# A change to a kernel

A Trainium2 kernel in raw Bass. Each change is traced through the code before it is run; then its result is given, and at the end why.

## The inputs

From the reference program:

~~~python
kernel_name = 'mk_conv_preact_d2_conv_nchw16_c7ac28'
_drawn_inputs = setup_inputs
def setup_inputs(seed: int = 0):
    np.random.seed(seed)
    _w = jnp.asarray
    def _rec_inputs():
        import jax
        import jax.numpy as jnp
        _gk = jax.random.key(seed)
        x = -0.000125 + 0.9999 * jax.random.normal(jax.random.fold_in(_gk, 1), (8, 16, 512, 512), jnp.float32)
        return x
    x = _rec_inputs()
    def _L0_conv_setup():
        import jax, jax.numpy as jnp
        import numpy as np
        from jax import lax
        K = 3
        P = 1
        _CONV_PAD = K - 1 - P
        def _rconv(a, w):
            return lax.conv_general_dilated(a, w, window_strides=(1, 1), padding=[(_CONV_PAD, _CONV_PAD), (_CONV_PAD, _CONV_PAD)], dimension_numbers=('NCHW', 'OIHW', 'NCHW'))
        key = jax.random.key(seed)
        k1, k2, k3, k4, k5 = jax.random.split(key, 5)
        N, C_IN, C_OUT, H, W = (8, 16, 16, 512, 512)
        x = jax.random.normal(k1, (N, C_IN, H, W), dtype=jnp.float32)
        scale = 1.0 / np.sqrt(C_IN * K * K)
        w_real = jax.random.normal(k2, (C_IN, C_OUT, K, K), dtype=jnp.float32) * scale
        w_imag = jax.random.normal(k3, (C_IN, C_OUT, K, K), dtype=jnp.float32) * scale
        b_real = jax.random.normal(k4, (C_OUT,), dtype=jnp.float32) * scale
        b_imag = jax.random.normal(k5, (C_OUT,), dtype=jnp.float32) * scale
        return {'x': x, 'w_real': w_real, 'w_imag': w_imag, 'b_real': b_real, 'b_imag': b_imag}
    _L0_conv_all = _L0_conv_setup()
    _L0_conv_in = {k: v for k, v in _L0_conv_all.items() if k in ('w_real', 'w_imag', 'b_real', 'b_imag', )}
    del _L0_conv_all
    def _L1_conv_setup():
        import jax, jax.numpy as jnp
        import numpy as np
        from jax import lax
        KERNEL_SIZE = 15
        def _mean_filter(x, k):
            B, C, H, W = x.shape
            pad = k // 2
            kh = jnp.ones((1, 1, k, 1), x.dtype) / k
            kw = jnp.ones((1, 1, 1, k), x.dtype) / k
            xr = x.reshape(B * C, 1, H, W)
            y = lax.conv_general_dilated(xr, kh, (1, 1), [(pad, pad), (0, 0)])
            y = lax.conv_general_dilated(y, kw, (1, 1), [(0, 0), (pad, pad)])
            return y.reshape(B, C, H, W)
        key = jax.random.key(seed)
        x = jax.random.normal(key, (8, 16, 512, 512), dtype=jnp.float32)
        return {'x': x}
    _L1_conv_all = _L1_conv_setup()
    _L1_conv_in = {k: v for k, v in _L1_conv_all.items() if k in ()}
    del _L1_conv_all
    return {
        "x": x,
        "L0_conv_w_real": _L0_conv_in["w_real"],
        "L0_conv_w_imag": _L0_conv_in["w_imag"],
        "L0_conv_b_real": _L0_conv_in["b_real"],
        "L0_conv_b_imag": _L0_conv_in["b_imag"],
    }
def setup_inputs(seed=0):
    import zlib
    import numpy as np
    out = dict(_drawn_inputs(seed))
    spreads = {}
    factors = {'L0_conv_b_real': 200.0, 'L0_conv_b_imag': 200.0}
    for name, (base, spread) in spreads.items():
        noise = np.random.default_rng([zlib.crc32(name.encode()), seed]).standard_normal(out[name].shape)
        drawn = base * np.exp(spread * noise) if base else spread * noise
        out[name] = jnp.asarray(drawn.astype(out[name].dtype))
    for name, factor in factors.items():
        out[name] = (out[name] * factor).astype(out[name].dtype)
    return out
~~~

## The kernel

This version passes the check below. Parts that the changes do not touch are left out, as marked.

~~~python
import itertools
from contextlib import ExitStack
import numpy as np
import concourse.bass as bass
from concourse import mybir
F32 = mybir.dt.float32
F16 = mybir.dt.float16
ALU = mybir.AluOpType
ACT = mybir.ActivationFunctionType
P = 128
B, C, H, W = 8, 16, 512, 512
HB = P // C
HL = HB // 2
HP = P // 2
T = H // HB
# ... lines 16 to 20 left out
R = K // 2
# ... lines 22 to 30 left out
PRIMED = 1
# ... lines 32 to 38 left out
NG = 4
# ... lines 40 to 112 left out
def build(nc, x, w_real, w_imag, b_real, b_imag, tab, bd_dram, out):
    x_v = x.rearrange("b c (s hl t) w -> b s c hl (t w)", s=2, hl=HL)
    out_v = out.rearrange("b c (s hl t) w -> b s c hl (t w)", s=2, hl=HL)
    with ExitStack() as ctx:
        def sb(name, shape, dt=F32):
            return ctx.enter_context(nc.sbuf_tensor(name, shape, dt))
        def sem(name):
            return ctx.enter_context(nc.semaphore(name))
        img = sb("img", [P, T, W])
        tb = {n: sb(n, list(tab[n].shape), tab[n].dtype) for n in TABLES if n not in IN_DRAM}
        vmat = sb("vmat", [NV, 12, NV], F16)
        cosw, sinw = tb["cosw"][:, :, QUARTER:], tb["cosw"][:, :, 0:HALF]
        arena = sb("arena", [P, 12 * W])
# ... lines 126 to 135 left out
        ob_all = sb("ob_all", [P, NS * 2 * W])
        ob = [ob_all[:, s * 2 * W:(s + 1) * 2 * W].rearrange("p (r w) -> p r w", r=2) for s in range(NS)]
        term_row = [[ob[s][:, i, :].rearrange("p (a j) -> p a j", a=2) for i in range(2)] for s in range(2)]
        q_row = [ob[2][:, s, :].rearrange("p (a j) -> p a j", a=2) for s in range(2)]
        stage = [ob_all[:, s * 3 * W:(s + 1) * 3 * W].bitcast(F16) for s in range(2)]
        assert GROUP_T * REC <= 6 * W
        vbase, vrow, vterm = q_row[0], q_row[1], term_row[0]
        hv = [sb(f"hv{l}", [NV, 2, HZ], F16) for l in range(2)]
        bd_all = sb("bd_all", [P, NG, REC], F16)
        bd = [bd_all[:, s].rearrange("p (j m) -> p j m", j=12) for s in range(NG)]
        flat_bd = bd_all[:].rearrange("p s r -> p (s r)").bitcast(F32)
        turn_mat = {n: flat_bd[:, i * P:(i + 1) * P]
                    for i, n in enumerate(("ident", "neg_ident", "neg_prev", "next_"))}
        uvw = [flat_bd[:, W + i * 12 * C:W + (i + 1) * 12 * C].rearrange("p (j c) -> p j c", j=12)
               for i in range(2)]
        wrap_mat = [sb(f"wrap_mat{s}", [P, P], F16) for s in range(NG)]
        wrap_row = sb("wrap_row", [P, W], F16)
        wrap_high = sb("wrap_high", [P, W], F16)
        block_mat = sb("block_mat", [P, 9, P])
        kappa = sb("kappa", [P, 3, T, 2])
# ... lines 156 to 161 stand in the diff
        mean_row = sb("mean_row", [P, C])
        edge = sb("edge", [P, 8])
        stat = sb("stat", [P, T, 6])
        parity_mean = stat[:, :, 1:6:3]
        sc = sb("sc", [P, 28])
        xt_ps = ctx.enter_context(nc.psum_tensor("xt_ps", [P, 8, P], F16))
        h_ps = ctx.enter_context(nc.psum_tensor("h_ps", [P, 2, W], F32))
        p0_own = [ctx.enter_context(nc.psum_tensor(f"p0_{i}", [P, W], F32)) for i in range(3)]
        p0 = [p0_own[0][:], h_ps[:, 1], p0_own[1][:], p0_own[2][:]]
        p1 = ctx.enter_context(nc.psum_tensor("p1", [P, W], F32))
        p2 = ctx.enter_context(nc.psum_tensor("p2", [P, W], F32))
        uv_ps, c_ps = p0[2], p0[3]
        c_tab = c_ps[:, P:4 * P].rearrange("p (i t a) -> p i t a", i=3, a=2)
        turned_ps = [h_ps[:, s, :].rearrange("p (k m) -> p k m", k=NQ) for s in range(2)]
        tab_in, w_in, zeroed = sem("tab_in"), sem("w_in"), sem("zeroed")
        setup_chain, setup_done = sem("setup_chain"), sem("setup_done")
        vmat_spaced, vmat_in = sem("vmat_spaced"), sem("vmat_in")
# ... lines 179 to 184 left out
        vg_done, vxt_made, vxt_kept, vh_made, vh_kept = (sem("vg_done"), sem("vxt_made"), sem("vxt_kept"),
                                                         sem("vh_made"), sem("vh_kept"))
        v_mixed, v_rows, v_stacked, v_high, v_wrap = (sem("v_mixed"), sem("v_rows"), sem("v_stacked"),
                                                      sem("v_high"), sem("v_wrap"))
        v_means, v_meant, kappa_made, c_made, c_kept = (sem("v_means"), sem("v_meant"), sem("kappa_made"),
                                                        sem("c_made"), sem("c_kept"))
        known_made = sem("known_made")
        vg_split, vh_split = sem("vg_split"), sem("vh_split")
        bd_made = sem("bd_made")
        bd_stored = [sem(f"bd_stored{s}") for s in range(2)]
        bd_in = [sem(f"bd_in{s}") for s in range(NG)]
        g_done, g_split, xt_made, xt_kept, h_made, h_kept, h_split = (
            sem("g_done"), sem("g_split"), sem("xt_made"), sem("xt_kept"), sem("h_made"), sem("h_kept"),
            sem("h_split"))
        p1_half, p2_half, p0_half = sem("p1_half"), sem("p2_half"), sem("p0_half")
        mix_step = sem("mix_step")
# ... lines 201 to 208 stand in the diff
        moved, presummed, head_ready, tail_ready = sem("moved"), sem("presummed"), sem("head_ready"), sem("tail_ready")
        head_chain, tail_chain = sem("head_chain"), sem("tail_chain")
        mats_ready, mean_made, mean_spread = sem("mats_ready"), sem("mean_made"), sem("mean_spread")
        mean_kept, bordered = sem("mean_kept"), sem("bordered")
        turned, high_done, low_done, banded = sem("turned"), sem("high_done"), sem("low_done"), sem("banded")
        row_kept = sem("row_kept")
        row_out = sem("row_out")
        stored = [sem(f"stored{s}") for s in range(NS)]
        flat = img[:, T - SCRATCH:T, :].rearrange("p t w -> p (t w)")
        raw = [flat[:, i * 144:(i + 1) * 144].rearrange("p (o a b) -> p o a b", o=C, a=3) for i in range(2)]
        vraw = [flat[:, (2 + i) * 144:(3 + i) * 144].rearrange("p (o a b) -> p o a b", o=C, a=3)
                for i in range(2)]
        aa = flat[:, 576:864].rearrange("p (r f o b) -> p r f o b", r=2, f=3, o=C)
        base = flat[:, 864:1152].rearrange("p (f j o) -> p f j o", f=3, j=6)
        spaced = flat[:, 1152:1152 + 6 * NV].rearrange("p (j m) -> p j m", j=6)
        spaced16 = flat[:, 1440:1440 + 6 * NV].bitcast(F16).rearrange("p (j m) -> p j m", j=12)
# ... lines 225 to 235 left out
        def row_matrices(engine, link, room, terms):
            scr, full = room
            for j in terms:
# ... lines 239 to 243 left out
                link(engine.tensor_tensor(full, scr, part(0), ALU.add))
                link(engine.tensor_tensor(scr, part(2), trig(1), ALU.mult))
                link(engine.tensor_tensor(full, scr, full, ALU.add))
# ... lines 247 to 250 left out
        def _(sp):
            for n in TABLES:
                if n not in IN_DRAM:
                    sp.dma_start(tb[n][:], tab[n]).then_inc(tab_in, 16)
            sp.wait_ge(zeroed, 1)
            for i, wr in enumerate((w_real, w_imag)):
                w_flat = wr.rearrange("i o a b -> i (o a b)")
                for k in range(2):
                    sp.dma_start(flat[k * HP:(k + 1) * HP, i * 144:(i + 1) * 144],
                                 w_flat.unsqueeze(1).broadcast_to([C, HL, 144])).then_inc(w_in, 16)
                for k in range(3):
                    sp.dma_start(flat[32 * k:32 * k + C, (2 + i) * 144:(3 + i) * 144], w_flat).then_inc(w_in, 16)
            for i, br in enumerate((b_real, b_imag)):
                sp.dma_start(sc[0:HP:HL, 20 + i:21 + i], br.rearrange("(c o) -> c o", o=1)).then_inc(w_in, 16)
            def load(b, k):
                for i in range(2):
                    sp.dma_start(img[i * HP:(i + 1) * HP, k * CHUNK:(k + 1) * CHUNK, :].rearrange("p t w -> p (t w)"),
                                 x_v[b, i, :, :, k * CHUNK * W:(k + 1) * CHUNK * W]).then_inc(loaded[k], 16)
            def store(b, j, s):
                sp.wait_ge(row_out, PRIMED + b * T + j * 2 + 2)
                for i in range(2):
                    sp.dma_start(out_v[b, i, :, :, j * (2 * W):(j + 1) * (2 * W)],
# ... lines 273 to 275 left out
            sp.wait_ge(vmat_spaced, 1)
            for k in range(3):
                sp.dma_start(vmat[k * C:(k + 1) * C, :, :].rearrange("p j m -> p (j m)"),
                             spaced16[32 * k:32 * k + C, :, :].rearrange("p j m -> p (j m)")).then_inc(vmat_in, 16)
            sp.wait_ge(vmat_in, 48)
            sp.wait_ge(setup_done, 1)
            for k in range(NCH - SCRATCH // CHUNK, NCH):
                load(0, k)
            for g in range(T // GROUP_T):
                sp.wait_ge(bd_made, g + 1)
                sp.dma_start(bd_dram[g * GROUP_T:(g + 1) * GROUP_T].rearrange("t p r -> p t r"),
                             stage[g % 2][:, 0:GROUP_T * REC].rearrange("p (t r) -> p t r", t=GROUP_T)
                             ).then_inc(bd_stored[g % 2], 16)
            for s in range(2):
                sp.wait_ge(bd_stored[s], 8 * (T // GROUP_T))
            sp.dma_start(tail, tab["hilbert_kernel"]).then_inc(bias_in, 16)
            def matrices(b):
                def fetch(t, s):
                    sp.dma_start(bd_all[:, s], bd_dram[t]).then_inc(bd_in[s], 16)
                    sp.dma_start(wrap_mat[s][:], tab["wrap_h16"][t]).then_inc(bd_in[s], 16)
                sp.wait_ge(uv_summed, PRIMED + (b + 1) * NCH)
                for t in range(NG):
# ... lines 298 to 304 stand in the diff
                if last < T - K:
                    sp.wait_ge(moved, b * NDIFF + last + 1)
                elif last <= T - R - 2:
                    sp.wait_ge(turned, b * T + last + R + 2)
                else:
                    sp.wait_ge(row_out, PRIMED + b * T + last + 1)
                load(b + 1, k)
            with sp.Fori(0, B - 1) as b:
                matrices(b)
                for j in range(T // 2):
                    store(b, j, j % NS)
                    if j == 4:
                        sp.wait_ge(turned, b * T + 1)
                        sp.dma_start(tail, tab["hilbert_kernel"]).then_inc(bias_in, 16)
                    k = (j - 5) // 2
                    if j >= 5 and j % 2 == 1 and k <= NCH - 3:
                        refill(b, k)
# ... lines 322 to 327 left out
            for s in range(NS):
                sp.wait_ge(stored[s], PRIMED + 32 * B * USES[s])
        @block.tensor
        def _(pe):
            mm = nc.tensor.matmul
            pe.wait_ge(tab_in, 16 * len(tb))
            def group_mean(n):
                pe.wait_ge(s_mean, n)
                mm(c_ps[:, 16:17], tb["group_mean"][:], sc[:, 0:1], start=True, stop=True).then_inc(s_gmean, 1)
            def group_variance(n):
                pe.wait_ge(s_dev, n)
                mm(c_ps[:, 17:18], tb["group_mean"][:], sc[:, 3:4], start=True, stop=True).then_inc(s_gvar, 1)
# ... lines 340 to 347 left out
            def hilbert(dst, cols, rows=P):
                for a in range(2):
                    for half in range(2):
                        k = 2 * (1 - a) + half
                        for i, (lx, lt) in enumerate(((0, 0), (0, 1), (1, 0))):
                            m = mm(dst(a), xT[:, 4 * lx + k, 0:rows], tb["hilbert16"][:, lt, k, 0:cols],
                                   start=(half == 0 and i == 0), stop=(half == 1 and i == 2))
                return m
            def product(dst, mat, j, parts, start, stop):
                for i, (lm, lp) in enumerate(((0, 0), (0, 1), (1, 0))):
                    m = mm(dst, mat(6 * lm + j), parts(lp), start=start and i == 0, stop=stop and i == 2)
                return m
            def edge_terms(mat, rows):
                def add(c0, c1, j, z, first, last):
                    for i, (lm, lp) in enumerate(((0, 0), (0, 1), (1, 0))):
                        m = mm(c_ps[0:rows, c0:c1], mat(6 * lm + j), z(lp), start=first and i == 0,
                               stop=last and i == 2, skip_group_check=True)
# ... lines 365 to 369 left out
                add(0, 4, 3, opp(0), True, False)
                add(2, 6, 5, opp(2), False, False)
                add(2, 4, 2, same(2), False, False)
                return add(2, 4, 4, same(4), False, True)
            def sum_row(b, k, s, r, row, start=False, stop=False):
# ... lines 375 to 378 left out
                m = mm(uv_ps[0:NV, :], w, img[:, row, :], start=start, stop=stop)
# ... lines 380 to 385 left out
            def front_turn(n, s):
                pe.wait_ge(g_split, PRIMED + n + 1)
                pe.wait_ge(xt_kept, PRIMED + n)
                turn(gp[s]).then_inc(xt_made, 1)
            def front_hilbert(n):
                pe.wait_ge(xt_kept, PRIMED + n + 1)
                pe.wait_ge(h_split, PRIMED + n)
                hilbert(lambda a: h_ps[:, 0, a * HALF:(a + 1) * HALF], HALF).then_inc(h_made, 1)
            def layer0(b):
                pe.wait_ge(s_scale, b * 2 + 1)
                mm(c_ps[0:NV, 18:20], tb["to_virtual"][:], sc[:, 8:10], start=True, stop=True).then_inc(s_vsum, 1)
                pe.wait_ge(kappa_made, b + 1)
                for i in range(3):
                    for f in range(3):
                        m = mm(c_tab[:, i], block_mat[:, 3 * i + f, :], kappa[:, f], start=(f == 0), stop=(f == 2))
# ... lines 401 to 409 left out
                pe.wait_ge(xt_kept, PRIMED + b * T + 1)
# ... lines 411 to 415 left out
                for pt, jg, jh in ((p1[:], 2, 3), (p2[:], 4, 5), (p0[0], 0, 1)):
# ... lines 417 to 421 left out
                def front(i, s, first):
                    n = b * T + i * NG + s
                    if first * NG + s + 1 < T:
                        front_hilbert(n + 1)
                    if first * NG + s + 2 < T:
                        front_turn(n + 2, (s + 2) % NG)
                def mix(i, s, first):
                    n = b * T + i * NG + s
                    def low(h, j):
                        return bd[s][h * HP:(h + 1) * HP, j, :]
                    def g_part(h, l):
                        return gp[s][h * HP:(h + 1) * HP, l, :]
                    def h_part(h, l):
                        return hp[s % 2][h * HP:(h + 1) * HP, l]
                    def half_terms(bank, j, i3, half, opens, closes):
                        lm, lp = ((0, 0), (0, 1), (1, 0))[i3]
                        for own in (True, False):
                            out_half = half if own else 1 - half
                            m = mm(bank[out_half * HP:(out_half + 1) * HP, :],
                                   low(half, 6 * lm + (j if own else j + 1)),
                                   (g_part if own else h_part)(half, lp),
                                   start=opens and i3 == 0, stop=closes and i3 == 2, skip_group_check=True)
# ... lines 444 to 487 stand in the diff
                pe.wait_ge(v_means, b + 1)
                for j in range(3):
                    m = mm(c_ps[:, 40 + 2 * j:42 + 2 * j], tb["from_virtual"][:, j, :], vmean[:], start=True, stop=True)
                m.then_inc(v_meant, 1)
                mix(0, 0, 0)
                for s in range(1, NG):
                    front(0, s, 0)
                    if s == NG - 1:
                        pe.wait_ge(known_made, b + 1)
                    mix(0, s, 0)
                with pe.Fori(1, T // NG - 1) as i:
                    for s in range(NG):
                        front(i, s, 1)
                        mix(i, s, 1)
                for s in range(NG):
                    front(T // NG - 1, s, T // NG - 1)
# ... lines 504 to 506 left out
            def layer1(b, follow):
                def turn_row(u, *terms):
                    for k in range(NQ):
                        for i, (mat, row) in enumerate(terms):
                            m = mm(turned_ps[u % 2][:, k, :], row[:, k * P:(k + 1) * P], mat,
# ... lines 512 to 526 left out
                def box_row(u):
                    pe.wait_ge(low_done, b * T + u + 1)
                    pe.wait_ge(row_out, PRIMED + b * T + u)
                    for k in range(NQ):
                        lo, hi = max(k * P - R, 0), min(k * P + P + R, W)
                        for l in range(2):
                            m = mm(p0[0][:, lo:hi], parts[u % 2][:, l, k, :],
                                   tb["band16"][:, lo - k * P + R:hi - k * P + R],
                                   start=(u == 0 and k == 0 and l == 0),
                                   stop=(u == T - 1 and k == NQ - 1 and l == 1), skip_group_check=True)
# ... lines 537 to 541 left out
                mm(c_ps[:, 24:24 + C], sc[:, 24:25].broadcast_to([P, P]), mean_in[:], start=True, stop=True).then_inc(mean_spread, 1)
# ... lines 543 to 564 left out
            with pe.Fori(0, B - 1) as b:
                layer0(b)
                layer1(b, True)
            layer0(B - 1)
            layer1(B - 1, False)
        @block.scalar
        def _(act):
            def copy(out_, in_):
                return nc.scalar.activation(out_, in_, ACT.Identity)
            def deviation(n):
                act.wait_ge(s_var, n)
                nc.scalar.activation(sc[:, 5:6], sc[:, 4:5], ACT.Sqrt).then_inc(s_sd, 1)
            act.wait_ge(setup_done, 1)
            with act.Fori(0, B) as b:
                deviation(b * 2 + 1)
                act.wait_ge(s_scale, b * 2 + 1)
                act.wait_ge(row_out, PRIMED + b * T)
# ... lines 582 to 588 stand in the diff
                    nc.scalar.activation(halves(g32), row, ACT.Identity,
                                         bias=sc[:, 9:10], scale=sc[:, 8:9]).then_inc(g_done, 1)
                def keep_turned(n):
                    act.wait_ge(xt_made, n + 1)
                    act.wait_ge(h_made, PRIMED + n)
                    nc.scalar.activation(xT.rearrange("p k (s m) -> p k s m", s=2)[:, :, ::-1, :],
                                         xt_ps[:].rearrange("p k (s m) -> p k s m", s=2),
                                         ACT.Identity).then_inc(xt_kept, 1)
# ... lines 597 to 603 stand in the diff
                    act.wait_ge(half_made, n + 1)
                    for a in range(2):
                        row = img[:, t, a:W:2]
                        ins = nc.scalar.activation(row, row, ACT.Identity, bias=half_row[:, s, a:a + 1])
                    ins.then_inc(x1_whole, 1)
                normalise(0, 0, 0)
                act.wait_ge(s_vscale, b + 1)
                act.wait_ge(uv_summed, PRIMED + (b + 1) * NCH)
                for dst in (halves(gp[3][0:NV, 0, :]), vbase[0:NV]):
                    ins = nc.scalar.activation(dst, parity(uv_ps[0:NV, :]), ACT.Identity,
                                               bias=sc[0:NV, 13:14], scale=sc[0:NV, 12:13])
                ins.then_inc(vg_done, 1)
                act.wait_ge(vxt_made, b + 1)
                copy(xT[:, :, 0:NV], xt_ps[:, :, 0:NV]).then_inc(vxt_kept, 1)
                normalise(0, 1, 0)
                act.wait_ge(vh_made, b + 1)
                nc.scalar.activation(hv[0][:, :, 0:HALF + NZ], h_ps[0:NV, :, 0:HALF + NZ],
# ... lines 621 to 625 left out
                def slot(i, s, first):
                    n = b * T + i * NG + s
                    t = first * NG + s
# ... lines 629 to 632 left out
                    if t + 1 < T:
                        keep_hilbert(n + 1, (s + 1) % NG, first + (s + 1) // NG)
                    if t + 2 < T:
                        keep_turned(n + 2)
                    if t == 0:
                        act.wait_ge(v_stacked, b + 1)
                        nc.scalar.activation(wrap_high[:], p0[2], ACT.Identity, scale=sc[:, 27:28]).then_inc(v_high, 1)
# ... lines 640 to 666 left out
                scaled(turn_mat["ident"], tb["ident"][:], sc[:, 10:11]).then_inc(mats_ready, 1)
                scaled(turn_mat["neg_prev"], tb["prev"][:], sc[:, 17:18]).then_inc(mats_ready, 1)
                high_part(0)
                scaled(turn_mat["next_"], tb["next_"][:], sc[:, 10:11]).then_inc(mats_ready, 1)
                scaled(turn_mat["neg_ident"], tb["ident"][:], sc[:, 17:18]).then_inc(mats_ready, 1)
                for u in range(1, T):
                    high_part(u)
                    if u <= R:
                        copy(kept_row[u - 1], img[:, u - 1, :]).then_inc(row_kept, 1)
        @block.vector
        def _(dve):
            V = nc.vector
            count = [0]
            def link(ins, s=setup_chain):
                count[0] += 1
                ins.then_inc(s, 1)
                dve.wait_ge(s, count[0])
# ... lines 684 to 689 stand in the diff
            dve.wait_ge(tab_in, 16 * len(tb))
            dve.wait_ge(w_in, 16 * (2 * (2 + 3) + 2))
            V.tensor_reduce(sc[:, 0:1], flat[:, 0:2 * 144], mybir.AxisListType.X, ALU.max,
                            apply_absolute_value=True).then_inc(max_w, 1)
            dve.wait_ge(max_all, 1)
            link(V.tensor_scalar(sc[:, 2:3], sc[:, 1:2], 1e-30, None, ALU.max))
            link(V.tensor_scalar(unscale, sc[:, 2:3], 1.0 / (MAT_SCALE * ROW_SCALE), None, ALU.mult))
            link(V.reciprocal(sc[:, 3:4], sc[:, 2:3]))
            link(V.tensor_scalar(flat[:, 0:4 * 144], flat[:, 0:4 * 144], sc[:, 3:4], MAT_SCALE, ALU.mult, ALU.mult))
            link(V.tensor_scalar(tb["cosw"][:], tb["cosw"][:], unscale, None, ALU.mult))
            link(V.tensor_scalar(sc[:, 26:27], sc[:, 3:4], MAT_SCALE * ROW_SCALE / WRAP_SCALE, None, ALU.mult))
            link(V.tensor_tensor(sc[:, 27:28], sc[:, 26:27], tb["low_rows"][:], ALU.mult))
            wr, wi = raw
            link(V.tensor_copy(aa[:, 0, 0], wr[:, :, 1]))
            link(V.tensor_copy(aa[:, 1, 0], wi[:, :, 1]))
            link(V.tensor_tensor(aa[:, 0, 1], wr[:, :, 0], wr[:, :, 2], ALU.add))
            link(V.tensor_tensor(aa[:, 1, 1], wi[:, :, 0], wi[:, :, 2], ALU.add))
# ... lines 707 to 709 left out
            def combine(dst, re, im, sr, si):
# ... lines 711 to 718 left out
                pair(2, re, ALU.add, sr)
                pair(3, im, ALU.add, -si)
# ... lines 721 to 723 left out
            dve.sem_inc(base_ready, 1)
# ... lines 725 to 738 left out
            for primed in (t1_done, t2_done, t_added, q_done, x1_done, g_split, xt_kept, h_made, h_split, p0_ready,
                           row_out, *stored):
                dve.sem_inc(primed, PRIMED)
            def count_row(b, t):
                if t % CHUNK == 0:
                    dve.wait_ge(loaded[t // CHUNK], b * 32 + 32)
                V.bn_stats(stat[:, t, :], img[:, t, :]).then_inc(rows_counted, 1)
# ... lines 746 to 762 left out
            def statistics(n, b):
# ... lines 764 to 768 left out
                V.bn_aggr(sc[:, 0:2], stat[:].rearrange("p t s -> p (t s)")).then_inc(s_mean, 1)
# ... lines 770 to 773 left out
                V.scalar_tensor_tensor(sc[:, 3:4], sc[:, 2:3], sc[:, 2:3], sc[:, 1:2],
                                       ALU.mult, ALU.add).then_inc(s_dev, 1)
                dve.wait_ge(s_gvar, n)
                V.tensor_scalar(sc[:, 4:5], c_ps[:, 17:18], EPS, None, ALU.add).then_inc(s_var, 1)
# ... lines 778 to 781 left out
                lk(V.tensor_scalar(sc[:, 11:12], sc[:, 11:12], -0.5, 1.5, ALU.mult, ALU.add))
# ... lines 783 to 792 left out
            def layer0(b):
# ... lines 794 to 800 left out
                for s in range(NS):
                    dve.wait_ge(stored[s], PRIMED + b * (32 * USES[s]))
# ... lines 803 to 809 left out
                lk(V.tensor_scalar(kappa[:, 0], parity_mean, sc[:, 8:9], sc[:, 9:10], ALU.mult, ALU.add))
# ... lines 811 to 819 left out
                lk(V.scalar_tensor_tensor(known[:], c_tab[:, 2], unscale, parity_mean, ALU.mult, ALU.add))
                V.scalar_tensor_tensor(known[:, 0, 0:1], bcol[:, 0:1], 1.0 / HALF, known[:, 0, 0:1],
                                       ALU.mult, ALU.add).then_inc(c_kept, 1)
# ... lines 823 to 826 left out
                V.tensor_tensor(img[:, 0, 0:1], img[:, 0, 0:1], bcol[:, 0:1], ALU.add).then_inc(bias_added, 1)
                dve.wait_ge(bias_added, 2 * b + 1)
                dve.wait_ge(bias_in, 16 * b + 16)
                V.scalar_tensor_tensor(img[:, 0, :], tail[:], bcol[:, 1:2], img[:, 0, :],
                                       ALU.mult, ALU.add).then_inc(bias_added, 1)
# ... lines 832 to 834 left out
                for dst, pt, cc, wave in ((t1, p1, 4, cosw), (t2, p2, 0, sinw)):
                    for a in range(2):
                        ins = V.scalar_tensor_tensor(dst[0:NV, a, :], pt[0:NV, a * HALF:(a + 1) * HALF],
                                                     edge[0:NV, cc + a:cc + a + 1], wave[0:NV, a, :],
                                                     ALU.add, ALU.mult)
                lk(ins)
                lk(V.tensor_tensor(t1[0:NV], t1[0:NV], t2[0:NV], ALU.add))
                for a in range(2):
                    ins = V.tensor_scalar(vbase[0:NV, a, :], p0[0][0:NV, a * HALF:(a + 1) * HALF],
                                          edge[0:NV, 2 + a:3 + a], unscale[0:NV], ALU.add, ALU.mult)
                lk(ins)
                V.tensor_tensor(vrow[0:NV], vbase[0:NV], t1[0:NV], ALU.add).then_inc(v_rows, 1)
                dve.wait_ge(v_rows, b + 1)
                lk(V.tensor_reduce(vmean[:], vrow[0:NV], mybir.AxisListType.X, ALU.add))
# ... lines 849 to 855 left out
                V.scalar_tensor_tensor(wrap_row[:], p0[2], sc[:, 26:27], wrap_high[:],
                                       ALU.mult, ALU.subtract).then_inc(v_wrap, 1)
# ... lines 858 to 860 left out
                for f in range(2):
                    for a in range(2):
                        ins = V.scalar_tensor_tensor(known[:, :, a], tb["trig_h"][:, f], vwrap[:, 1 + f, a:a + 1],
                                                     known[:, :, a], ALU.mult, ALU.add)
                    lk(ins)
                for a in range(2):
                    ins = V.tensor_scalar(known[:, :, a], known[:, :, a], vwrap[:, 0, a:a + 1], 0.5, ALU.add, ALU.mult)
                ins.then_inc(known_made, 1)
                dve.wait_ge(known_made, b + 1)
                def wave_terms(n, t, s, first):
                    t1, t2 = term_row[s % 2]
                    if first * NG + s > 1:
                        dve.wait_ge(t_added, PRIMED + n - 1)
                    dve.wait_ge(p1_ready, n + 1)
                    for a in range(2):
                        ins = V.scalar_tensor_tensor(t1[:, a, :], p1[:, a * HALF:(a + 1) * HALF],
                                                     bias_c[:, 1, t, 1 - a:2 - a], cosw[:, a, :],
                                                     ALU.subtract, ALU.mult)
                    ins.then_inc(t1_done, 1)
                    dve.wait_ge(p2_ready, n + 1)
                    for a in range(2):
                        ins = V.scalar_tensor_tensor(t2[:, a, :], p2[:, a * HALF:(a + 1) * HALF],
                                                     bias_c[:, 0, t, 1 - a:2 - a], sinw[:, a, :],
                                                     ALU.add, ALU.mult)
                    ins.then_inc(t2_done, 1)
                def finish_row(n, t, s, first):
                    dve.wait_ge(q_done, PRIMED + n + 1)
                    dve.wait_ge(p0_ready, PRIMED + n + 1)
                    V.scalar_tensor_tensor(parity(img[:, t, :]), halves(p0[s]), unscale, q_row[s % 2],
# ... lines 890 to 900 stand in the diff
                    if t >= 1:
                        wave_terms(n - 1, i * NG + s - 1, (s - 1) % NG, first - (s < 1))
                    if t + 1 < T:
                        low_hilbert(n + 1, (s + 1) % NG)
                    if t >= 2:
                        finish_row(n - 2, i * NG + s - 2, (s - 2) % NG, first - (s < 2))
                for s in range(NG):
                    slot(0, s, 0)
                for s in range(NG):
                    slot(1, s, 1)
                with dve.Fori(2, T // NG - 1) as i:
                    for s in range(NG):
                        slot(i, s, 2)
                for s in range(NG):
                    slot(T // NG - 1, s, T // NG - 1)
# ... lines 916 to 922 stand in the diff
                assert links[0] == LINKS, links[0]
            def layer1(b, follow):
                def low_part(u):
                    dve.wait_ge(high_done, b * T + u + 1)
                    V.tensor_tensor(parts[u % 2][:, 1], turned_ps[u % 2], parts[u % 2][:, 0],
                                    ALU.subtract).then_inc(low_done, 1)
                def border(u):
                    dve.wait_ge(turned, b * T + u + 1)
                    first, op = (0, ALU.add) if u <= R else (HP + HL - 1, ALU.subtract)
                    edge_cols = turned_ps[u % 2][:, :, first:first + HP - HL + 1:HL]
                    V.tensor_tensor(edge_cols, edge_cols, mean_row[:].unsqueeze(1).broadcast_to([P, NQ, C]),
                                    op).then_inc(bordered, 1)
                def add_box(u):
                    j = u // 2
                    if u % 2 == 0:
                        dve.wait_ge(stored[j % NS], PRIMED + 32 * (b * USES[j % NS] + j // NS))
                    dve.wait_ge(banded, b * T + u + 1)
                    V.scalar_tensor_tensor(ob[j % NS][:, u % 2, :], p0[0], 1.0 / (K * K * BOX_SCALE), img[:, u, :],
                                           ALU.mult, ALU.add).then_inc(row_out, 1)
                dve.wait_ge(presummed, b * 2 + 2)
                dve.wait_ge(s_scale, b * 2 + 2)
                V.tensor_scalar(tail, tail, sc[:, 10:11], sc[:, 23:24], ALU.mult, ALU.add).then_inc(tail_ready, 1)
# ... lines 945 to 966 left out
        def _(pool):
            G = nc.gpsimd
            pool.wait_ge(max_w, 1)
            G.partition_all_reduce(sc[:, 1:2], sc[:, 0:1], P, bass.bass_isa.ReduceOp.max).then_inc(max_all, 1)
            pool.wait_ge(tab_in, 16 * len(tb))
            def sum_weights(b, k):
                pool.wait_ge(uv_summed, PRIMED + b * NCH + max(k - 1, 0))
                rows = tb["virt_h"][:, k * CHUNK:(k + 1) * CHUNK, :].rearrange("p t j -> p (t j)")
                G.tensor_tensor(uvw[k % 2][:, :, 0:C], rows.unsqueeze(2).broadcast_to([P, 12, C]),
# ... lines 976 to 984 left out
            row_matrices(G, link, scratch_g, range(4, 6))
            pool.wait_ge(setup_done, 1)
            def layer0(b):
                def split_g(n, s):
                    pool.wait_ge(g_done, n + 1)
                    G.tensor_tensor(gp[s][:, 1, :], g32, gp[s][:, 0, :], ALU.subtract).then_inc(g_split, 1)
                def add_terms(n, t, s, first):
                    q = q_row[s % 2]
                    if first * NG + s > 1:
                        pool.wait_ge(x1_done, PRIMED + n - 1)
                    pool.wait_ge(t2_done, PRIMED + n + 1)
                    G.tensor_tensor(q, term_row[s % 2][0], term_row[s % 2][1], ALU.add).then_inc(t_added, 1)
                    pool.wait_ge(t_added, PRIMED + n + 1)
                    G.tensor_tensor(q, q, parity(img[:, t, :]), ALU.add).then_inc(q_done, 1)
                def presum(n, t):
                    total, links = (head, head_chain) if t <= R else (tail, tail_chain)
                    at_r, start = (t, 0) if t <= R else (t - (T - R), T - R)
                    pool.wait_ge(x1_whole, n + 1)
                    if at_r == 0:
                        return
                    rows = R if t <= R else R - 1
                    if at_r == 1:
                        ins = G.tensor_tensor(total, img[:, start, :], img[:, t, :], ALU.add)
                    else:
# ... lines 1009 to 1014 stand in the diff
                    if t + 3 < T:
# ... lines 1016 to 1021 stand in the diff
                pool.wait_ge(bias_added, 2 * b + 2)
                for t in range(1, 3):
                    split_g(b * T + t, t)
                for t in range(R + 5):
                    slot(t // NG, t % NG, t // NG, sum_t=t - 4 if t >= 4 else None)
                assert (R + 5) % NG == 0
                with pool.Fori((R + 5) // NG, T // NG - 1) as i:
                    for s in range(NG):
                        slot(i, s, 2)
# ... lines 1031 to 1036 stand in the diff
                def difference(u):
                    if u >= R + 3:
                        pool.wait_ge(turned, b * T + u - 1)
                    G.tensor_tensor(diff[u % 2], img[:, u + R, :], img[:, u - R - 1, :],
                                    ALU.subtract).then_inc(moved, 1)
                pool.wait_ge(s_scale, b * 2 + 2)
                for u in range(R + 1, T - R):
                    difference(u)
                    if follow and u >= LAG - 1 and (u - (LAG - 1)) % CHUNK == 0:
                        sum_weights(b + 1, (u - (LAG - 1)) // CHUNK)
                if follow:
                    for k in range((T - R - LAG) // CHUNK + 1, NCH):
                        sum_weights(b + 1, k)
            for k in range(made[0], NCH):
                sum_weights(0, k)
            with pool.Fori(0, B - 1) as b:
                layer0(b)
# ... lines 1054 to 1075 left out
~~~

## The check

Each version is built for the chip and then run in the instruction-level simulator with its race detector on. The run must end, and the outputs must be finite and agree with the reference within bounds. A version can fail by a data race, a semaphore race, a deadlock, NaN or inf, wrong values, a read of memory that it has not written, or a refusal by the build. The simulator fills memory that was never written with NaN and refuses most reads of bytes that still belong to an earlier tile. The race detector takes semaphore waits and drains, with what follows from them, as order. Queue order serves between TensorE's matmuls and transposes, except in the row-tile case below; on another engine it does not order a compute instruction's write after an earlier compute instruction's read, whatever the distance. It also counts as data races, when nothing orders them, two engines on one PSUM bank and 32-partition quadrant, reads included; two matmuls from different row tiles of one tiling mode into one bank and quadrant; and two Pool instructions in which different Q7 cores both read or both write the same 16 partitions, the cores being counted from each operand's start partition. A wait on an engine's compute instruction covers its earlier compute instructions. Most reads of SBUF or PSUM bytes last written under another tensor's name are refused, padding included.

## Change 1, to the kernel above

~~~diff
--- before.py
+++ after.py
@@ -156,6 +156,7 @@
         bias_c = sb("bias_c", [P, 2, T, 2])
         known = sb("known", [P, T, 2])
         half_row = sb("half_row", [P, NG, 2])
+        minus_half = sb("minus_half", [P, 2])
         vmean = sb("vmean", [NV, 2])
         vwrap = sb("vwrap", [P, 3, 2])
         mean_in = sb("mean_in", [P, C])
@@ -201,8 +202,9 @@
         p1_ready, p2_ready, p0_ready = sem("p1_ready"), sem("p2_ready"), sem("p0_ready")
         t1_done, t2_done, t_added, q_done, x1_done = (sem("t1_done"), sem("t2_done"), sem("t_added"), sem("q_done"),
                                                       sem("x1_done"))
-        x1_counted, half_made, x1_whole, stat_fixed = (sem("x1_counted"), sem("half_made"), sem("x1_whole"),
-                                                       sem("stat_fixed"))
+        x1_counted, half_scaled, half_made, x1_whole, stat_fixed = (sem("x1_counted"), sem("half_scaled"),
+                                                                    sem("half_made"), sem("x1_whole"),
+                                                                    sem("stat_fixed"))
         bias_in, bias_added = sem("bias_in"), sem("bias_added")
         base_ready, pool_matrices = sem("base_ready"), sem("pool_matrices")
         max_w, max_all = sem("max_w"), sem("max_all")
@@ -298,7 +300,7 @@
                     fetch(t, t)
                 with sp.Fori(1, T // NG) as i:
                     for s in range(NG):
-                        sp.wait_ge(p0_ready, b * T + i * NG + (PRIMED + s - NG + 1))
+                        sp.wait_ge(p2_ready, b * T + i * NG + (s - NG + 1))
                         fetch(i * NG + s, s)
             def refill(b, k):
                 last = (k + 1) * CHUNK - 1
@@ -444,44 +446,45 @@
                         return m
                     pe.wait_ge(bd_in[s], 32 * (b * (T // NG) + i + 1))
                     pe.wait_ge(h_split, PRIMED + n + 1)
-                    pe.wait_ge(t1_done, PRIMED + n)
-                    pe.sem_inc(mix_step, 1)
-                    first_half = [(p1[:], 2)] * 3 + [(p0[s], 0)] * 3 + [(p2[:], 4)] * 3
+                    if first == 0 and s == 0:
+                        pe.wait_ge(v_wrap, b + 1)
+                    if first > 0:
+                        pe.wait_ge(x1_done, PRIMED + n - (NG - 1))
+                    mm(p0[s], wrap_mat[s][:], wrap_row[:], start=True, stop=False, skip_group_check=True)
+                    first_half = [(p0[s], 0)] * 3 + [(p2[:], 4)] * 3 + [(p1[:], 2)] * 3
                     for r in range(10):
                         if r == 1:
+                            pe.wait_ge(t1_done, PRIMED + n)
+                            pe.sem_inc(mix_step, 1)
+                        if r == 3:
                             pe.wait_ge(t2_done, PRIMED + n)
-                            pe.sem_inc(mix_step, 1)
-                        if r == 3 and first > 0:
-                            pe.wait_ge(x1_done, PRIMED + n - (NG - 1))
                             pe.sem_inc(mix_step, 1)
                         if r < 9:
                             bank, j = first_half[r]
                             if r == 6:
-                                pe.wait_ge(p2_half, n + 1)
+                                pe.wait_ge(p1_half, n + 1)
                                 pe.sem_inc(mix_step, 1)
-                            m = half_terms(bank, j, r % 3, 0, r < 6, r >= 6)
+                            m = half_terms(bank, j, r % 3, 0, 3 <= r < 6, r >= 6)
                             if r == 2:
-                                m.then_inc(p1_half, 1)
+                                m.then_inc(p0_half, 1)
                             if r == 5:
-                                m.then_inc(p0_half, 1)
+                                m.then_inc(p2_half, 1)
                             if r == 8:
-                                m.then_inc(p2_ready, 1)
+                                m.then_inc(p1_ready, 1)
                         if r >= 1:
                             bank, j = first_half[(r + 5) % 9]
                             if r == 4:
-                                pe.wait_ge(p1_half, n + 1)
+                                pe.wait_ge(p0_half, n + 1)
                                 pe.sem_inc(mix_step, 1)
                             if r == 7:
-                                pe.wait_ge(p0_half, n + 1)
+                                pe.wait_ge(p2_half, n + 1)
                                 pe.sem_inc(mix_step, 1)
                             m = half_terms(bank, j, (r - 1) % 3, 1, r <= 3, r > 3)
                             if r == 3:
-                                m.then_inc(p2_half, 1)
+                                m.then_inc(p1_half, 1)
                             if r == 6:
-                                m.then_inc(p1_ready, 1)
-                    if first == 0 and s == 0:
-                        pe.wait_ge(v_wrap, b + 1)
-                    mm(p0[s], wrap_mat[s][:], wrap_row[:], start=False, stop=True, skip_group_check=True).then_inc(p0_ready, 1)
+                                m.then_inc(p0_ready, 1)
+                    m.then_inc(p2_ready, 1)
                 front(0, 0, 0)
                 pe.wait_ge(v_rows, b + 1)
                 mm(p0[2], tb["stack_virtual"][:], vrow[0:NV, :, :], start=True, stop=True).then_inc(v_stacked, 1)
@@ -582,7 +585,7 @@
                 def normalise(i, s, first=1):
                     n = b * T + i * NG + s
                     if first > 0:
-                        act.wait_ge(p0_ready, PRIMED + n - (NG - 1))
+                        act.wait_ge(p2_ready, n - (NG - 1))
                     row = parity(img[:, i * NG + s, :])
                     act.wait_ge(g_split, PRIMED + n)
                     nc.scalar.activation(halves(gp[s][:, 0, :]), row, ACT.Identity, bias=sc[:, 9:10], scale=sc[:, 8:9])
@@ -597,7 +600,7 @@
                 def keep_hilbert(n, s, first=1):
                     act.wait_ge(h_made, PRIMED + n + 1)
                     if first * NG + s > 1:
-                        act.wait_ge(p0_ready, PRIMED + n - 1)
+                        act.wait_ge(p2_ready, n - 1)
                     nc.scalar.activation(hp[s % 2][:, 0], halves(h_ps[:, 0]), ACT.Identity,
                                          scale=1.0 / TAB_SCALE).then_inc(h_kept, 1)
                 def add_half_row(n, t, s):
@@ -684,6 +687,7 @@
             dve.sem_inc(uv_summed, PRIMED)
             V.memset(sc[:, 0:24], 0.0)
             V.memset(sc[:, 24:25], 1.0 / HB)
+            V.memset(minus_half[:], -0.5)
             V.memset(flat[:, 0:4 * 144], 0.0)
             V.memset(spaced, 0.0).then_inc(zeroed, 1)
             dve.wait_ge(zeroed, 1)
@@ -890,11 +894,6 @@
                                            ALU.mult, ALU.add).then_inc(x1_done, 1)
                     dve.wait_ge(x1_done, PRIMED + n + 1)
                     V.bn_stats(stat[:, t, :], img[:, t, :]).then_inc(x1_counted, 1)
-                    if first * NG + s >= NG:
-                        dve.wait_ge(x1_whole, n - (NG - 1))
-                    dve.wait_ge(x1_counted, n + 1)
-                    V.scalar_tensor_tensor(half_row[:, s, :], stat[:, t, 1:6:3], -0.5, known[:, t, :],
-                                           ALU.mult, ALU.add).then_inc(half_made, 1)
                 def slot(i, s, first):
                     n = b * T + i * NG + s
                     t = first * NG + s
@@ -916,7 +915,8 @@
                 wave_terms(b * T + T - 1, T - 1, (T - 1) % NG, T // NG)
                 for t in (T - 2, T - 1):
                     finish_row(b * T + t, t, t % NG, T // NG)
-                dve.wait_ge(half_made, (b + 1) * T)
+                dve.wait_ge(x1_counted, (b + 1) * T)
+                dve.wait_ge(half_scaled, (b + 1) * T)
                 V.scalar_tensor_tensor(parity_mean, parity_mean, 0.5, known[:], ALU.mult, ALU.add).then_inc(stat_fixed, 1)
                 dve.wait_ge(stat_fixed, b + 1)
                 statistics(b * 2 + 2, b)
@@ -1009,6 +1009,14 @@
                         pool.wait_ge(links, b * (rows - 1) + at_r - 1)
                         ins = G.tensor_tensor(total, total, img[:, t, :], ALU.add)
                     ins.then_inc(links if at_r < rows else presummed, 1)
+                def mean_half(n, t, s, first):
+                    if first * NG + s >= NG:
+                        pool.wait_ge(x1_whole, n - (NG - 1))
+                    pool.wait_ge(x1_counted, n + 1)
+                    G.tensor_tensor(half_row[:, s, :], stat[:, t, 1:6:3], minus_half[:], ALU.mult).then_inc(half_scaled, 1)
+                    pool.wait_ge(half_scaled, n + 1)
+                    G.tensor_tensor(half_row[:, s, :], half_row[:, s, :], known[:, t, :],
+                                    ALU.add).then_inc(half_made, 1)
                 def slot(i, s, first, sum_t=None):
                     n = b * T + i * NG + s
                     t = first * NG + s
@@ -1016,6 +1024,8 @@
                         split_g(n + 3, (s + 3) % NG)
                     if t >= 1:
                         add_terms(n - 1, i * NG + s - 1, (s - 1) % NG, first - (s < 1))
+                    if t >= 3:
+                        mean_half(n - 3, i * NG + s - 3, (s + 1) % NG, first - (s < 3))
                     if sum_t is not None:
                         presum(b * T + sum_t, sum_t)
                 split_g(b * T, 0)
@@ -1031,6 +1041,8 @@
                 for t in range(T - NG, T):
                     slot(t // NG, t % NG, t // NG, sum_t=t - 4 if t - 4 >= T - R else None)
                 add_terms(b * T + T - 1, T - 1, (T - 1) % NG, T // NG)
+                for t in range(T - 3, T):
+                    mean_half(b * T + t, t, t % NG, T // NG)
                 for t in range(T - 4, T):
                     presum(b * T + t, t)
             def layer1(b, follow):
~~~

### Trace

1. The hunks in order.
 - New SBUF tile `minus_half` [P,2], 8 bytes per partition.
 - New semaphore `half_scaled`.
 - SP `fetch` waits on `p2_ready` without PRIMED instead of `p0_ready`.
 - PE `mix`: the wrap matmul moves first with start=True. Bank order becomes p0, p2, p1 for half 0 and p1, p0, p2 for half 1. The waits and the `p*_half` and `p*_ready` increments move with it.
 - ACT `normalise` and `keep_hilbert` wait on `p2_ready`.
 - DVE memsets `minus_half`; `finish_row` loses its `half_row` computation and two waits.
 - The DVE tail waits on `x1_counted` and `half_scaled`.
 - Pool gains `mean_half`, called in its slots from t=3 and three times at the tail.

2. PE loop by hand, `first_half` = p0 ×3, p2 ×3, p1 ×3.
 - Half 0 visits p0 at r=0..2, p2 at 3..5, p1 at 6..8.
 - Half 1 takes index (r+5)%9: r=1..3 gives 6,7,8 (p1), r=4..6 gives 0,1,2 (p0), r=7..9 gives 3,4,5 (p2).
 - Product index j follows the bank tuple, so p0, p2 and p1 keep 0, 4 and 2.

3. Do the start flags keep every term? p0 is opened by the wrap matmul over 128 partitions × 512 columns; `opens` is false for r=0..2 and for half 1 at r=4..6, so all of these add. p2 opens at r=3 (`3 <= r < 6`, i3=0) with one matmul per output half, and half 1 adds at r=7..9. p1 opens from half 1 at r=1 (`r <= 3`, i3=0), and half 0 adds at r=6..8. The Trainium skill's PSUM page says `first_mm` clears the bank over the quadrants written; the two output halves are different quadrants, so neither opening disturbs the other. The sums are the same terms in another order.

4. Can two row tiles meet in one bank? Half 0 uses rows 0-63 and half 1 rows 64-127, both writing both output halves.
 - p0: half 1 waits at r=4 for `p0_half`, given at r=2.
 - p1: half 0 waits at r=6 for `p1_half`, given at r=3.
 - p2: half 1 waits at r=7 for `p2_half`, given at r=5.
 
 Each increment is issued before its wait, so PE cannot block itself. The wrap matmul is full-array, a different tiling mode from the half terms; half 0 follows it in TensorE queue order, and half 1 follows through `p0_half`.

5. Row to row: p1 at r=1 waits `t1_done` for row n-1, and p2 at r=3 waits `t2_done` for row n-1, both before the first touch. p0[s] waits `x1_done` PRIMED+n-3, row n-4, before the wrap matmul. For the first four rows: p0[0] was last read for `vbase`, behind `v_rows`; p0[2] is read for `wrap_row`, behind `v_wrap`, now waited on before row 0's first matmul; p0[3] is `c_ps`, behind `known_made`. p0[1] is h_ps bank 1, whose virtual reader precedes `v_rows`. p1's first touch now comes from row tile 64, but DVE's virtual reads of p1 also lie before `v_rows`.

6. Does the earlier `v_wrap` wait make a cycle? DVE needs `v_high`, from ACT slot 0 after `keep_hilbert(1)`, `keep_turned(2)` and `v_stacked`. PE has issued `front_hilbert(1)`, `front_turn(2)` and the stack matmul before mix(0,0). `keep_hilbert(1)` has no ready wait, as index 1 is not above 1. DVE's `wave_terms` come after `known_made`. No printed dependency returns to mix(0,0).

7. Ready signals. `p0_ready` sits on r=6's half 1 matmul, the last p0 term, with half 0 complete by `p0_half`. `p1_ready` sits on r=8's half 0 matmul, the last p1 term. `p2_ready` sits on the final m at r=9. DVE then reads a bank PE has finished; PE's next row starts in another p0 bank.

8. Release of operands. `p0_ready` no longer ends the row, so readers needing the whole mix must use `p2_ready`. SP for i=1, s=0, b=0: wait ≥ 4-3 = 1, row 0 complete. ACT `normalise` row 4: ≥ 1; row 63: ≥ 60, row 59 complete, matching gp[3]. `keep_hilbert` row 2: ≥ 1, row 0 complete, matching hp[0]. `p2_ready` is not in the primed list, and `wave_terms` also counts it from n+1, so dropping PRIMED is correct. The low hp part is DVE's `low_hilbert`, whose body is left out.

9. Pool `mean_half`, producers. `minus_half` is memset on DVE long before `x1_counted`; `known` finishes before `known_made`, also earlier on DVE; stat row t is written by the `bn_stats` that raises `x1_counted` n+1. A wait on an engine's compute instruction covers its earlier compute instructions. All operands are fp32 SBUF [P,2], legal for GpSimd. The in-place add waits for `half_scaled`, and both operations use the same partitions per core.

10. Indices: Pool slot t=3 gives row 0, s=(3+1)%4=0, first 0. Slot 7 gives row 4, s=0, first 1, waiting `x1_whole` ≥ 1, so ACT has finished with half_row slot 0. Slot 63 gives row 60; the tail covers 61, 62, 63. Every row is made once.

11. Is something lost with DVE's removed waits? ACT's write of img row t must follow `bn_stats` reading it: Pool waits `x1_counted` before `half_made`, which ACT awaits. DVE's rewrite of `parity_mean` must follow Pool's stat reads: `half_scaled` ≥ (b+1)*64 covers the only instruction reading stat. The `x1_counted` wait orders DVE's own statistics. Pool's later read of `known` against next batch's write goes through `half_made`, ACT's `x1_whole`, `presum` and `presummed` b*2+2, which DVE awaits.

12. Does moving the work to Pool close a cycle? Pool slot j needs `x1_counted` of row j-3, made in DVE slot j-1, which needs `q_done` of j-3 (Pool slot j-2), `p2_ready` of j-2 and Hilbert row j from ACT slot j-1. The lines placing `add_half_row` and `normalise` in ACT's slot are left out; an add lag of three rows with `normalise` ahead of it closes, as does a lag of four. Pool's `presum(t-4)` runs after slot t-1 has made that row's half. At the tail, `add_terms(63)` precedes `mean_half(61..63)`, and DVE's last finishes need only `q_done`. No cycle appears in printed lines.

13. Space grows by 8 bytes plus possible padding; the total cannot be formed. `mix_step` has no printed waiter, so its smaller count matters to nothing shown.

14. No fault was found. The riskiest new access is the reuse of gp, hp and `wrap_mat` now that p0 finishes early, closed by the waits on `p2_ready`. Pool's stat read against `parity_mean` is closed by `dve.wait_ge(half_scaled, (b + 1) * T)`. The residual doubt is ACT's unseen slot order. The forecast is a pass.

Verdict before the run: it passes the check (chance of passing: 88 in 100).

### Result

The version passed the check. It also gave the right result on a Trainium2 chip.

## Why change 1 passed

A near version failed with a data race:

~~~text
RaceCondition: Single-core race (core 0)
WRITE(bd_all) without proper synchronization with prior op READ(bd_all) which is PE instruction #208, but this WRITE is only synchronized with PE instructions through #207. The current op is SDMA packets on HWDGE queue of SP (qSPDynamicHW) engines 0,1,2,3,4,5,6,7,8,9,10,11,12,13,14,15 (#90 on engine 0).
Prior Instruction I-1354 :  PE Matmult out=[dt.float32@p1_set:[[512, 64], [1, 512]]] in=[dt.float16@arena_set+1536:[[12288, 64], [1, 512]], dt.float16@bd_all_set+128:[[3072, 64], [1, 64]]] start_tensor_calc=False stop_tensor_calc=False tile_size=(64, 64) tile_position=(0, 0) 
[cut]
~~~

From that version to this one:

~~~diff
--- before.py
+++ after.py
@@ -301,5 +301,5 @@
                 with sp.Fori(1, T // NG) as i:
                     for s in range(NG):
-                        sp.wait_ge(p0_ready, b * T + i * NG + (PRIMED + s - NG + 1))
+                        sp.wait_ge(p2_ready, b * T + i * NG + (s - NG + 1))
                         fetch(i * NG + s, s)
             def refill(b, k):
@@ -586,5 +586,5 @@
                     n = b * T + i * NG + s
                     if first > 0:
-                        act.wait_ge(p0_ready, PRIMED + n - (NG - 1))
+                        act.wait_ge(p2_ready, n - (NG - 1))
                     row = parity(img[:, i * NG + s, :])
                     act.wait_ge(g_split, PRIMED + n)
@@ -601,5 +601,5 @@
                     act.wait_ge(h_made, PRIMED + n + 1)
                     if first * NG + s > 1:
-                        act.wait_ge(p0_ready, PRIMED + n - 1)
+                        act.wait_ge(p2_ready, n - 1)
                     nc.scalar.activation(hp[s % 2][:, 0], halves(h_ps[:, 0]), ACT.Identity,
                                          scale=1.0 / TAB_SCALE).then_inc(h_kept, 1)
~~~

The riskiest spot is the release of row operands. In the passing code `p0_ready` is raised by the last p0 term, at `m.then_inc(p0_ready, 1)` under `if r == 6`, and ten half-term matmuls follow it: four into p1 (r=7, 8) and six into p2 (r=7 to 9). All ten read `bd[s]`, and each reads gp or hp beside it. The row now ends with `m.then_inc(p2_ready, 1)`, so SP must wait for that before `sp.dma_start(bd_all[:, s], bd_dram[t])`. `sp.wait_ge(p2_ready, b * T + i * NG + (s - NG + 1))` does so; at b=0, i=1, s=0 it asks for 1, row 0 whole.

The near version kept `p0_ready` there. Its message says the DMA's write of `bd_all` was synchronised with PE only through #207, although #208 also reads it. The printed operands fit: #208 writes p1 without start at tile (0, 0) and reads `bd_all_set+128`, which is j=2 of slot 0. That is likely the r=7 half 0 own term, and #207 the r=6 matmul raising `p0_ready`.

ACT's two waits moved the same way for gp and hp. The near version had `p0_ready` there too, but its printed message names only `bd_all`, so no race on gp or hp is shown. The deciding rule is the check's: a wait on an engine's compute instruction covers its earlier compute instructions, never its later ones.

The trace in hindsight. Step 8 decided it: "`p0_ready` no longer ends the row", with SP's count of 1 meaning row 0 whole.

Step 14 is false in "reuse of gp, hp and `wrap_mat` now that p0 finishes early": `wrap_mat[s]` is read only by the matmul that opens p0, before `p0_ready`; the fetched buffer at risk is `bd[s]`, which the trace never names.

Step 12 is false in "DVE's last finishes need only `q_done`": `finish_row` also has `dve.wait_ge(p0_ready, PRIMED + n + 1)`.

Steps 8 and 12 rested on left-out lines, `low_hilbert` and ACT's slot order. The pass settles for the simulator that no cycle or race lies there, and that the space of step 13 suffices; the chip's right result is a separate run.

To carry over. When matmul groups of a row are reordered, find which semaphore the last reader of each shared operand now raises, and check that every refill of that operand (`bd`, gp, hp here) waits on it or on a later compute instruction of that engine, directly or through another engine's wait, with its count adjusted for priming.
